# A change to a kernel

A Trainium2 kernel in raw Bass. Each change is traced through the code before it is run; then its result is given, and at the end why.

## The inputs

From the reference program:

~~~python
kernel_name = 'mk_cond_seq_d4_seqx_r4_a05c5b'
~~~

The reference program's inputs, by name, type and shape:

~~~text
x: float32 [4, 512, 512]
cond_2048: float32 [4, 512]
pos_BxS: int32 [4, 512]
mask_1x1xSxS_ff0: float32 [1, 1, 512, 512]
L0_cond_W_ada: float32 [1024, 512]
L0_cond_b_ada: float32 [1024]
L0_cond_Wq: float32 [512, 512]
L0_cond_Wkd: float32 [128, 512]
L0_cond_Wku: float32 [128, 128]
L0_cond_Wvu: float32 [128, 128]
L0_cond_Wo: float32 [512, 512]
L1_cond_ln1_w: float32 [512]
L1_cond_ln1_tw: float32 [512, 512]
L1_cond_ln2_w: float32 [512]
L1_cond_ln2_tw: float32 [512, 512]
L1_cond_Wq: float32 [512, 512]
L1_cond_Wk: float32 [64, 512]
L1_cond_Wv: float32 [64, 512]
L1_cond_Wo: float32 [512, 512]
L1_cond_Wg: float32 [2048, 512]
L1_cond_Wu: float32 [2048, 512]
L1_cond_Wd: float32 [512, 2048]
L2_cond_Wqkv: float32 [1536, 512]
L2_cond_q_bias: float32 [512]
L2_cond_v_bias: float32 [512]
L2_cond_scale_mul_log: float32 [1, 16, 1, 1]
L2_cond_Wproj: float32 [512, 512]
L2_cond_bproj: float32 [512]
L2_cond_Wada: float32 [3072, 512]
L2_cond_bada: float32 [3072]
L2_cond_Wfc1: float32 [2048, 512]
L2_cond_bfc1: float32 [2048]
L2_cond_Wfc2: float32 [512, 2048]
L2_cond_bfc2: float32 [512]
L3_cond_W1: float32 [8, 64, 256]
L3_cond_b1: float32 [8, 256]
L3_cond_W2: float32 [8, 256, 64]
L3_cond_b2: float32 [8, 64]
L3_cond_emb_W: float32 [512, 1024]
L3_cond_emb_b: float32 [1024]
L3_cond_ln_g: float32 [512]
L3_cond_ln_b: float32 [512]
L3_cond_out_W: float32 [512, 512]
L3_cond_out_b: float32 [512]
~~~

## The kernel

This version passes the check below. Parts that the changes do not touch are left out, as marked.

~~~python
from contextlib import ExitStack
import numpy as np
# ... lines 3 to 8 stand in the diff
AX_X = mybir.AxisListType.X
P = 128
B, T, D = 4, 512, 512
C = D // P
TT = T // P
HID = 2048
HC = 256
NCH = HID // HC
# ... lines 17 to 19 left out
class Step:
    n = {}
    def pe(self, k, e, b, at): pass
    def act(self, k, e, b, at): pass
    def dve(self, k, e, b, at): pass
    def pool(self, k, e, b, at): pass
def start_wait(k, e, at, *names):
    for name in names:
# ... lines 28 to 38 stand in the diff
        start_wait(k, e, at, "act", "dve", "pool")
        if not s.rms:
            for c in range(C):
                mm = e.matmul(k.bank(0), k.ones[:], s.src(b, c), start=c == 0, stop=c == C - 1)
            mm.then_inc(k.done["pe"], 1)
        for c in range(C):
            e.wait_ge(k.done["act"], at["act"] + c + 1)
            mm = e.matmul(k.bank(1), k.ones[:], k.t1[:, c, :], start=c == 0, stop=c == C - 1)
# ... lines 47 to 67 stand in the diff
            if not s.rms:
                e.wait_ge(k.done["dve"], at["dve"] + c + 1)
            e.activation(k.t1[:, c, :], s.centred(k, b, c), ACT.Square).then_inc(k.done["act"], 1)
        e.wait_ge(k.done["pe"], at["pe"] + s.n["pe"])
        e.activation(k.sd[:], k.bank(1), ACT.Sqrt, bias=s.eps, scale=1.0)\
            .then_inc(k.done["act"], 1)
# ... lines 74 to 85 stand in the diff
    def __init__(s, groups, mats, put_act, put_dve, width=T, only=None, load=None):
        s.groups, s.mats, s.put_act, s.put_dve, s.width, s.only = groups, mats, put_act, put_dve, width, only
        s.load = load
        to_act = [s.by(g) == "act" for g in range(groups)]
        s.n = {"pe": groups, "act": sum(to_act), "dve": groups - sum(to_act)}
# ... lines 91 to 94 left out
    def pe(s, k, e, b, at):
        start_wait(k, e, at, "act", "dve", "pool")
        if s.load is not None:
            e.wait_ge(*s.load)
        for g in range(s.groups):
# ... lines 100 to 102 left out
            mats = s.mats(b, g)
            for i, (lhsT, rhs) in enumerate(mats):
                mm = e.matmul(k.bank(g % 4)[:, 0:s.width], lhsT, rhs,
                              start=i == 0, stop=i == len(mats) - 1)
            mm.then_inc(k.done["pe"], 1)
    def act(s, k, e, b, at):
        if s.n["act"]:
            start_wait(k, e, at, "act", "dve", "pe", "pool")
        for g in range(s.groups):
            if s.by(g) == "act":
                e.wait_ge(k.done["pe"], at["pe"] + g + 1)
                s.put_act(e, b, g, k.bank(g % 4)[:, 0:s.width]).then_inc(k.done["act"], 1)
    def dve(s, k, e, b, at):
        if s.n["dve"]:
            start_wait(k, e, at, "act", "dve", "pe", "pool")
        for g in range(s.groups):
            if s.by(g) == "dve":
                e.wait_ge(k.done["pe"], at["pe"] + g + 1)
                s.put_dve(e, b, g, k.bank(g % 4)[:, 0:s.width]).then_inc(k.done["dve"], 1)
class Rope(Step):
    def __init__(s, tiles, perm, cos, sin):
        s.tiles, s.perm, s.cos, s.sin = tiles, perm, cos, sin
        s.n = {"pe": len(tiles), "dve": 2 * len(tiles), "pool": len(tiles)}
    def pe(s, k, e, b, at):
        start_wait(k, e, at, "act", "dve", "pool")
        for g, z in enumerate(s.tiles):
            if g >= 4:
                e.wait_ge(k.done["dve"], at["dve"] + g - 3)
            e.matmul(k.bank(g % 4), s.perm, z, start=True, stop=True).then_inc(k.done["pe"], 1)
    def dve(s, k, e, b, at):
        start_wait(k, e, at, "act", "dve", "pe", "pool")
        for g in range(len(s.tiles)):
            e.wait_ge(k.done["pe"], at["pe"] + g + 1)
            e.tensor_tensor(k.ropet[:, g, :], k.bank(g % 4), s.sin, ALU.mult).then_inc(k.done["dve"], 1)
        for g, z in enumerate(s.tiles):
            e.wait_ge(k.done["dve"], at["dve"] + g + 1)
            e.wait_ge(k.done["pool"], at["pool"] + g + 1)
            e.tensor_tensor(z, z, k.ropet[:, g, :], ALU.add).then_inc(k.done["dve"], 1)
    def pool(s, k, e, b, at):
        start_wait(k, e, at, "act", "dve", "pe", "pool")
        for g, z in enumerate(s.tiles):
            e.wait_ge(k.done["pe"], at["pe"] + g + 1)
            e.tensor_tensor(z, z, s.cos, ALU.mult).then_inc(k.done["pool"], 1)
class Angles(Step):
# ... lines 147 to 152 left out
    def dve(s, k, e, b, at):
        start_wait(k, e, at, "act", "dve", "pe", "pool")
        done = [0]
        def inc(ins):
            done[0] += 1
            ins.then_inc(k.done["dve"], 1)
# ... lines 159 to 163 left out
        for src, parts, out in ((ang, (s.C1, s.C2, s.C3), k.sint), (r, (s.C1, s.C2), k.cost)):
            inc(e.tensor_scalar(kk, src, 1 / (2 * np.pi), s.MAGIC, ALU.mult, ALU.add))
            inc(e.tensor_scalar(kk, kk, s.MAGIC, None, ALU.subtract))
            for part in parts:
                inc(e.scalar_tensor_tensor(out=r, in0=kk, scalar=-part, in1=src, op0=ALU.mult, op1=ALU.add))
                src = r
# ... lines 170 to 173 left out
    def act(s, k, e, b, at):
        start_wait(k, e, at, "act", "dve", "pe", "pool")
        e.wait_ge(k.done["dve"], at["dve"] + s.n["dve"])
        e.activation(k.sinr[:], k.sint, ACT.Sin).then_inc(k.done["act"], 1)
        e.activation(k.cosr[:], k.cost, ACT.Sin).then_inc(k.done["act"], 1)
class Sign(Step):
    n = {"dve": 1}
    def dve(s, k, e, b, at):
        start_wait(k, e, at, "act", "dve", "pe", "pool")
        e.tensor_scalar(k.sinr[:], k.sinr[:], k.sign[:, 0:1], None, ALU.mult).then_inc(k.done["dve"], 1)
class QKNorm(Step):
# ... lines 185 to 197 left out
    def act(s, k, e, b, at):
        start_wait(k, e, at, "act", "dve", "pe", "pool")
        for g in range(2 * C + 1):
            if g < 2 * C:
                if g >= 4:
                    e.wait_ge(k.done["pe"], at["pe"] + g - 3)
                e.activation(k.t1[:, g % 4, :], s.tile(k, g), ACT.Square).then_inc(k.done["act"], 1)
            if g >= 1:
# ... lines 206 to 209 left out
                e.activation(k.ropet[:, f % 4, :], k.bank(f % 4), ACT.Sqrt).then_inc(k.done["act"], 1)
    def dve(s, k, e, b, at):
        start_wait(k, e, at, "act", "dve", "pe", "pool")
        for g in range(2 * C):
# ... lines 214 to 220 left out
            scale = k.smul[:, g:g + 1] if g < C else 1.0
            e.scalar_tensor_tensor(out=z, in0=z, scalar=scale, in1=r, op0=ALU.mult, op1=ALU.mult)\
                .then_inc(k.done["dve"], 1)
class Attention(Step):
    def __init__(s, H, q_of, k_of, v_of, dv, bias_loaded, tiles_of):
        s.bias_loaded, biased = bias_loaded, bias_loaded is not None
        s.H, s.q_of, s.k_of, s.v_of, s.dv, s.biased, s.tiles_of = H, q_of, k_of, v_of, dv, biased, tiles_of
        s.U = TT * H
        s.pe_order, s.act_order, s.dve_order = [], [], []
        for t in range(s.U + 8):
            if t < s.U:
                s.pe_order.append(("scores", t))
                s.dve_order.append(("max", t))
                s.act_order.append(("exp", t))
            if 0 <= t - 2 < s.U:
                s.pe_order.append(("turn", t - 2))
                (s.act_order if t % 2 == 0 else s.dve_order).append(("copy", t - 2))
            if 0 <= t - 3 < s.U:
                s.pe_order.append(("values", t - 3))
            if t >= 4 and (t - 4) % H == H - 1 and t - 4 < s.U:
                s.dve_order += [("recip", (t - 4) // H), ("norm", (t - 4) // H)]
            if t >= 6 and (t - 6) % H == H - 1 and t - 6 < s.U:
                s.pe_order.append(("outturn", (t - 6) // H))
                s.act_order.append(("outcopy", (t - 6) // H))
        s.i = {}
        for name, order in (("pe", s.pe_order), ("act", s.act_order), ("dve", s.dve_order)):
            for n, op in enumerate(order):
                s.i[op] = (name, n + 1)
        s.n = {"pe": len(s.pe_order), "act": len(s.act_order), "dve": len(s.dve_order)}
    def wait(s, k, e, at, kind, index):
        name, n = s.i[(kind, index)]
        e.wait_ge(k.done[name], at[name] + n)
    def S(s, k, u):
# ... lines 254 to 256 left out
    def pe(s, k, e, b, at):
        start_wait(k, e, at, "act", "dve", "pool")
        for kind, u in s.pe_order:
            if kind == "scores":
                if u >= 3:
                    s.wait(k, e, at, "max" if s.biased else "exp", u - 3)
                i, h = u // s.H, u % s.H
                mm = e.matmul(s.S(k, u), s.q_of(h, i), s.k_of(h, s.tiles_of(i)), start=True, stop=True)
            elif kind == "turn":
                s.wait(k, e, at, "exp", u)
                if u >= 2:
                    s.wait(k, e, at, "copy", u - 2)
                for j in range(s.tiles_of(u // s.H)):
                    mm = e.transpose(k.bank(3 + u % 2)[:, j * P:(j + 1) * P],
                                     k.Pb[:, u % 3, j * P:(j + 1) * P], k.ident[:])
            elif kind == "values":
                i, h = u // s.H, u % s.H
                s.wait(k, e, at, "copy", u)
                if h == 0 and i >= 2:
                    s.wait(k, e, at, "norm", i - 2)
                n = s.tiles_of(i)
                for j in range(n):
                    mm = e.matmul(s.O(k, i)[:, h * s.dv:(h + 1) * s.dv],
                                  k.PT[:, u % 3, j * P:(j + 1) * P], s.v_of(h, j),
                                  start=j == 0, stop=j == n - 1)
            else:
                s.wait(k, e, at, "norm", u)
                if u >= 1:
                    s.wait(k, e, at, "outcopy", u - 1)
                for c in range(C):
                    mm = e.transpose(k.bank(7)[:, c * P:(c + 1) * P],
                                     k.hN[:, u, c * P:(c + 1) * P], k.ident[:])
            mm.then_inc(k.done["pe"], 1)
    def dve(s, k, e, b, at):
        start_wait(k, e, at, "act", "dve", "pe", "pool")
        for kind, u in s.dve_order:
            if kind == "max":
                s.wait(k, e, at, "scores", u)
                if u >= 3:
                    s.wait(k, e, at, "turn", u - 3)
                    s.wait(k, e, at, "exp", u - 3)
                w = P * s.tiles_of(u // s.H)
                if s.biased:
                    e.wait_ge(s.bias_loaded, 16)
                    ins = e.tensor_tensor_reduce(k.Pb[:, u % 3, 0:w], s.S(k, u), k.bias[:, u // s.H, 0:w],
                                                 -1.0, 3.0e38, ALU.add, ALU.min, k.nmax[:, u:u + 1])
                else:
                    ins = e.tensor_reduce(k.nmax[:, u:u + 1], s.S(k, u), AX_X, ALU.max, negate=True)
            elif kind == "copy":
                s.wait(k, e, at, "turn", u)
                if u >= 3:
                    s.wait(k, e, at, "values", u - 3)
                w = P * s.tiles_of(u // s.H)
                ins = e.tensor_copy(k.PT[:, u % 3, 0:w], k.bank(3 + u % 2)[:, 0:w])
            elif kind == "recip":
                s.wait(k, e, at, "exp", u * s.H + s.H - 1)
                ins = e.reciprocal(k.rsum[:, u * s.H:(u + 1) * s.H], k.sums[:, u * s.H:(u + 1) * s.H])
            else:
                s.wait(k, e, at, "recip", u)
                s.wait(k, e, at, "values", u * s.H + s.H - 1)
                ins = e.tensor_tensor(
                    k.hN[:, u, :].rearrange("p (h d) -> p h d", h=s.H),
                    s.O(k, u).rearrange("p (h d) -> p h d", h=s.H),
                    k.rsum[:, u * s.H:(u + 1) * s.H].unsqueeze(2).to_broadcast([P, s.H, s.dv]), ALU.mult)
            ins.then_inc(k.done["dve"], 1)
    def act(s, k, e, b, at):
        start_wait(k, e, at, "act", "dve", "pe", "pool")
        for kind, u in s.act_order:
            if kind == "exp":
                s.wait(k, e, at, "max", u)
                w = P * s.tiles_of(u // s.H)
                src = k.Pb[:, u % 3, 0:w] if s.biased else s.S(k, u)
                if not s.biased and u >= 3:
                    s.wait(k, e, at, "turn", u - 3)
                ins = e.activation(k.Pb[:, u % 3, 0:w], src, ACT.Exp, bias=k.nmax[:, u:u + 1],
                                   scale=-1.0 if s.biased else 1.0, accum_out=k.sums[:, u:u + 1])
            elif kind == "copy":
                s.wait(k, e, at, "turn", u)
                if u >= 3:
                    s.wait(k, e, at, "values", u - 3)
                w = P * s.tiles_of(u // s.H)
                ins = e.activation(k.PT[:, u % 3, 0:w], k.bank(3 + u % 2)[:, 0:w], ACT.Copy)
            else:
                s.wait(k, e, at, "outturn", u)
# ... lines 341 to 395 stand in the diff
    ctx = ExitStack()
    with ctx:
        def sb(name, shape, dt=F32):
            return ctx.enter_context(nc.sbuf_tensor("sb_" + name, shape, dt))
        def sem(name):
            return ctx.enter_context(nc.semaphore(name))
        k = Kit()
# ... lines 403 to 423 stand in the diff
        k.ones = sb("ones", [P, P])
        perm = sb("perm", [P, 2, P])
        k.blockones = sb("blockones", [P, P])
        k.freq = sb("freq", [P, 1])
        k.sign = sb("sign", [P, 1])
        k.nmax = sb("nmax", [P, 64])
        k.sums = sb("sums", [P, 64])
        k.rsum = sb("rsum", [P, 64])
        k.smul = sb("smul", [P, C])
        cond = sb("cond", [P, 2, C, B])
        ADA = 48
        mod = sb("mod", [P, ADA, B])
        modb = sb("modb", [P, ADA])
        cols = sb("cols", [P, 80])
# ... lines 438 to 444 stand in the diff
        l_w = [sem(f"l_w{i}") for i in range(4)]
        l_bias = [sem(f"l_bias{i}") for i in range(2)]
        k.l_pos = sem("l_pos")
        l_vb = sem("l_vb")
        l_m = [sem(f"l_m{i}") for i in range(2)]
        s_zero = sem("s_zero")
# ... lines 451 to 457 stand in the diff
        R = lambda i, c: k.R[:, i, c, :]
        COLS = [("L1_cond_ln1_w", 4), ("L1_cond_ln2_w", 4), ("L2_cond_q_bias", 4), ("L2_cond_bproj", 4),
                ("L2_cond_bfc1", 16), ("L2_cond_bfc2", 4), ("L3_cond_b1", 16), ("L3_cond_b2", 4),
                ("L3_cond_ln_g", 4), ("L3_cond_ln_b", 4), ("L3_cond_out_b", 4)]
        col, o = {}, 0
        for name, n in COLS:
            col[name] = cols[:, o:o + n]
# ... lines 465 to 467 left out
        def view(w, base, width, n=C):
            return w[:, base:base + n * width].rearrange("p (c m) -> p c m", c=n)
        wq0, wkd, wo0 = view(W0, 0, D), view(W0, 2048, P), view(W0, 2560, D)
        wku, wvu = W0[:, 4608:5120], W0[:, 5120:5248]
        wq1, wk1, wv1, wo1 = view(W1, 0, D), view(W1, 2048, P), view(W1, 2560, 64), view(W1, 2816, D)
        wqkv2, wo2 = view(W0, 0, 3 * D), view(W0, 6144, D)
        w1e, w2e = view(W1, 0, P, ET), view(W1, 2048, P, ET)
        wout3 = view(W1, 4096, D)
        def rows(name):
            return a[name].rearrange("(c p) m -> p c m", p=P)
        def copies(dst, scale=lambda g: 1.0, bias=None):
            def put_act(e, b, g, bank):
                if bias is None:
                    return e.activation(dst(b, g), bank, ACT.Copy, scale=scale(g))
# ... lines 482 to 486 left out
        def residual(bias=None, gamma=None):
# ... lines 488 to 498 left out
        class Ada(Step):
            n = {"pe": 12}
            def pe(s, k, e, b, at):
                e.wait_ge(l_cond, 16)
                for j in range(12):
                    if j == 4:
                        e.wait_ge(k.done["dve"], 2)
                    e.wait_ge(l_m[j % 2], 16 * (j // 2 + 1))
                    w = k.WM[:, j % 2, 0:C * D].rearrange("p (c m) -> p c m", c=C)
                    for t in range(4):
                        for c in range(C):
                            mm = e.matmul(k.bank(0)[:, 4 * (4 * j + t):4 * (4 * j + t) + 4],
                                          w[:, c, t * P:(t + 1) * P], cond[:, int(j >= 4), c, :],
                                          start=c == 0, stop=c == C - 1)
                    mm.then_inc(k.done["pe"], 1)
            def act(s, k, e, b, at):
                e.wait_ge(l_cond, 16)
                e.activation(cond[:, 1, :, :], cond[:, 0, :, :], ACT.Silu).then_inc(k.done["act"], 1)
                e.wait_ge(l_const, 16 * n_const)
                e.activation(k.smul[:], k.smul[:], ACT.Exp).then_inc(k.done["act"], 1)
            def dve(s, k, e, b, at):
                e.memset(eps5[:], 1e-5).then_inc(k.done["dve"], 1)
                e.wait_ge(k.done["act"], 1)
                e.memset(eps6[:], 1e-6).then_inc(k.done["dve"], 1)
        Ada.n = {"pe": 12, "act": 2, "dve": 2}
        class Mods(Step):
            n = {"dve": 13}
            def dve(s, k, e, b, at):
                done = [0]
                def inc(ins):
                    done[0] += 1
                    ins.then_inc(k.done["dve"], 1)
# ... lines 531 to 537 left out
                for t0, n in ((0, 4), (8, 8), (24, 8), (40, 4)):
                    m = mod[:, t0:t0 + n, :]
                    inc(e.tensor_scalar(m, m, 1.0, None, ALU.add))
                inc(e.tensor_tensor(comb[:, 0], mod[:, 8:12, :], wide(col["L1_cond_ln1_w"]), ALU.mult))
                inc(e.tensor_tensor(comb[:, 1], mod[:, 12:16, :], wide(col["L1_cond_ln2_w"]), ALU.mult))
                inc(e.tensor_tensor(comb[:, 2], mod[:, 20:24, :], wide(col["L2_cond_bfc2"]), ALU.mult))
                inc(e.tensor_tensor(comb[:, 5], mod[:, 16:20, :], wide(col["L2_cond_bproj"]), ALU.mult))
                inc(e.tensor_tensor(comb[:, 3], mod[:, 40:44, :], wide(col["L3_cond_ln_g"]), ALU.mult))
                inc(e.tensor_tensor(comb[:, 4], mod[:, 40:44, :], wide(col["L3_cond_ln_b"]), ALU.mult))
                inc(e.tensor_tensor(comb[:, 4], comb[:, 4], mod[:, 44:48, :], ALU.add))
                assert done[0] == s.n["dve"], done
        v0 = k.R[:, 2, :, 0:P]
        v1 = k.R[:, 2, :, 0:64]
        v2 = k.R[:, 2, :, :]
        def attention(H, dv, khead, vhead, v, bias_loaded, tiles_of):
            d = D // H
            per = P // d
            return Attention(
                H,
                lambda h, i: k.R[d * (h % per):d * (h % per + 1), 0, h // per, i * P:(i + 1) * P],
                lambda h, n: k.R[d * (h % per):d * (h % per + 1), 1, khead(h), 0:n * P],
                lambda h, j: v[:, j, dv * vhead(h):dv * (vhead(h) + 1)], dv, bias_loaded, tiles_of)
        all_tiles = lambda i: TT
        def kv0(b, g):
            if g < C:
# ... lines 563 to 569 stand in the diff
                           lambda g: float(1 / np.sqrt(np.float32(32))) if g < C else 1.0), load=(l_w[0], 80)),
            Linear(C, kv0, *copies(lambda b, g: R(1, g))),
            Linear(TT, lambda b, g: kv0(b, g + C), *copies(lambda b, g: v0[:, g, :]), width=P),
            Rope([R(0, c) for c in range(C)], perm[:, 0, :], k.cosr[:], k.sinr[:]),
            Rope([R(1, c) for c in range(C)], perm[:, 0, :], k.cosr[:], k.sinr[:]),
            attention(16, 32, lambda h: h // 4, lambda h: h // 4, v0, l_bias[0], lambda i: i + 1),
# ... lines 576 to 582 stand in the diff
                   *copies(lambda b, g: R(1, 0))),
            Linear(TT, lambda b, g: [(k.hN[:, c, g * P:(g + 1) * P], wv1[:, c, :]) for c in range(C)],
                   *copies(lambda b, g: v1[:, g, :]), width=64),
            Rope([R(0, c) for c in range(C)], perm[:, 1, :], k.cosr[:], k.sinr[:]),
            Rope([R(1, 0)], perm[:, 1, :], k.cosr[:], k.sinr[:]),
# ... lines 588 to 594 stand in the diff
                start_wait(k, e, at, "act", "dve", "pe", "pool")
                e.wait_ge(l_vb, 16)
                for j in range(TT):
                    e.tensor_tensor(v2[:, j, :], v2[:, j, :], vbias, ALU.add).then_inc(k.done["pool"], 1)
        class ProjBias(Step):
            n = {"act": C}
            def act(s, k, e, b, at):
                start_wait(k, e, at, "act", "dve", "pe", "pool")
                for c in range(C):
# ... lines 604 to 610 stand in the diff
            Linear(C, lambda b, g: dense(wqkv2, hsrc)(b, g + C), *copies(lambda b, g: R(1, g))),
            Linear(TT, lambda b, g: [(k.hN[:, c, g * P:(g + 1) * P], wqkv2[:, c, 2 * D:3 * D])
                                     for c in range(C)],
                   *copies(lambda b, g: v2[:, g, :])),
            ValueBias(),
            QKNorm(),
            attention(16, 32, lambda h: h // 4, lambda h: h, v2, l_bias[1], all_tiles),
# ... lines 618 to 624 stand in the diff
            return e.activation(hide[:, g, :], bank, ACT.Gelu, bias=gelu_bias[:, g:g + 1], scale=1.0)
        layer3 = [
            Linear(ET, lambda b, g: [(w1e[:, g, :], k.xs(b, g // 4))], gelu_put, None, only="act",
# ... lines 628 to 646 stand in the diff
            starts.append(dict(total))
# ... lines 648 to 655 stand in the diff
        def wait_all(e, p):
            for name in NAMES:
                if starts[p][name]:
                    e.wait_ge(k.done[name], starts[p][name])
        def engine(e, name, first, last):
            for (stages, looped), start in list(zip(phases, starts))[first:last]:
                if not any(st.n.get(name, 0) or st.n == {} for st in stages):
                    continue
                per = {n: sum(st.n.get(n, 0) for st in stages) for n in NAMES}
                def body(b):
                    at = {n: start[n] + (b * per[n] if looped else 0) for n in NAMES}
                    for st in stages:
                        PICK[name](st)(k, e, b, at)
                        at = {n: at[n] + st.n.get(n, 0) for n in NAMES}
                if looped:
                    for b in range(B):
# ... lines 672 to 674 left out
        def run_pool(e, first, last):
            engine(e, "pool", first, last)
        block = ctx.enter_context(nc.Block())
        @block.sync
        def _(e):
# ... lines 680 to 683 left out
            for name, count in blocks:
                for j in range(count):
                    if n >= 2:
                        e.wait_ge(k.done["pe"], n - 1)
                    e.dma_start(k.WM[:, n % 2, 0:C * D].rearrange("p (c m) -> p c m", c=C),
                                rows(name)[:, :, j * D:(j + 1) * D]).then_inc(l_m[n % 2], 16)
                    n += 1
                    if n == 1:
                        for c in range(C):
                            e.dma_start(x[:, c, :, :], a["x"][c * P:(c + 1) * P]).then_inc(l_x, 16)
            def wait_phase(p):
# ... lines 695 to 713 stand in the diff
                per = {n: sum(st.n.get(n, 0) for st in layer3) for n in NAMES}
                e.wait_ge(k.done["dve"], starts[L3P]["dve"] + (b + 1) * per["dve"])
                e.dma_start(out[:, :, one(b), :], x[:, :, one(b), :]).then_inc(s_out, 16)
            e.wait_ge(s_out, 16 * B)
        @block.gpsimd
        def _(e):
# ... lines 720 to 727 left out
            for name, _ in COLS:
                e.dma_start(col[name], a[name]).then_inc(l_const, 16)
# ... lines 730 to 734 left out
            e.dma_start(k.bias[:], a["mask0"].rearrange("(i p) t -> p i t", p=P)).then_inc(l_bias[0], 16)
            for dst, name in ((wq0, "L0_cond_Wq"), (wkd, "L0_cond_Wkd"), (wo0, "L0_cond_Wo")):
                e.dma_start(dst, rows(name)).then_inc(l_w[0], 16)
            e.dma_start(wku, a["L0_cond_Wku"]).then_inc(l_w[0], 16)
            e.dma_start(wvu, a["L0_cond_Wvu"]).then_inc(l_w[0], 16)
            for dst, name in ((wq1, "L1_cond_Wq"), (wk1, "L1_cond_Wk"), (wv1, "L1_cond_Wv"), (wo1, "L1_cond_Wo")):
                e.dma_start(dst, rows(name)).then_inc(l_w[1], 16)
            run_pool(e, 0, L1P)
# ... lines 743 to 752 stand in the diff
                src1 = a["L3_cond_W1"].rearrange("(q h) l (t f) -> h l q t f", h=2, t=2)[half]
                dst1 = w1e[64 * half:64 * half + 64].rearrange("l (q h t) f -> l q h t f", h=2, t=2)[:, :, half]
                src2 = a["L3_cond_W2"].rearrange("(q h) (t p) l -> h p q t l", h=2, t=2)[half]
                dst2 = w2e.rearrange("p (q h t) l -> p q h t l", h=2, t=2)[:, :, half, :,
                                                                          64 * half:64 * half + 64]
                for q in range(4):
# ... lines 759 to 769 stand in the diff
            e.wait_ge(l_x, 16 * C)
            e.wait_ge(l_const, 16 * n_const)
            engine(e, "pe", 1, len(phases))
        @block.vector
        def _(e):
            engine(e, "dve", 0, 1)
            e.wait_ge(l_x, 16 * C)
            engine(e, "dve", 1, len(phases))
        @block.scalar
        def _(e):
            engine(e, "act", 0, 1)
            e.wait_ge(l_x, 16 * C)
            engine(e, "act", 1, len(phases))
def _layout(inputs):
    g = {n: np.asarray(v) for n, v in inputs.items()}
    T_ = lambda w: np.ascontiguousarray(w.T)
    column = lambda v: np.ascontiguousarray(v.reshape(-1, P).T)
    o = {"x": np.ascontiguousarray(g["x"].transpose(2, 0, 1)), "condT": T_(g["cond_2048"]),
         "pos": g["pos_BxS"], "mask": np.ascontiguousarray(g["mask_1x1xSxS_ff0"][0, 0])}
    for n in ("L0_cond_W_ada", "L0_cond_Wq", "L0_cond_Wkd", "L0_cond_Wvu", "L0_cond_Wo", "L1_cond_ln1_tw",
              "L1_cond_ln2_tw", "L1_cond_Wq", "L1_cond_Wv", "L1_cond_Wo", "L1_cond_Wg", "L1_cond_Wu",
              "L1_cond_Wd", "L2_cond_Wqkv", "L2_cond_Wproj", "L2_cond_Wada", "L2_cond_Wfc1", "L2_cond_Wfc2"):
# ... lines 792 to 803 left out
def _constants():
# ... lines 805 to 819 left out
    hidden = (np.abs(i[None] - i[:, None]) > 64) & ~(i % 64 == 0)[None] | (i[None] // P > i[:, None] // P)
# ... lines 821 to 834 left out
~~~

## The check

Each version is built for the chip and then run in the instruction-level simulator with its race detector on. The run must end, and the outputs must be finite and agree with the reference within bounds. A version can fail by a data race, a semaphore race, a deadlock, NaN or inf, wrong values, a read of memory that it has not written, or a refusal by the build. The simulator fills memory that was never written with NaN and refuses most reads of bytes that still belong to an earlier tile.

## Change 1, to the kernel above

~~~diff
--- before.py
+++ after.py
@@ -3,6 +3,7 @@
 import concourse.bass as bass
 from concourse import mybir
 F32 = mybir.dt.float32
+F32R = mybir.dt.float32r
 I32 = mybir.dt.int32
 ALU = mybir.AluOpType
 ACT = mybir.ActivationFunctionType
@@ -28,11 +29,12 @@
         if not (isinstance(at[name], int) and at[name] == 0):
             e.wait_ge(k.done[name], at[name])
 class Norm(Step):
-    def __init__(s, src, out, A, Bias, eps, rms=False, func=None, extra=None):
-        s.src, s.out, s.A, s.Bias, s.eps, s.rms, s.extra = src, out, A, Bias, eps, rms, extra
+    def __init__(s, src, A, Bias, eps, rms=False, func=None, pair=None, extra=None):
+        s.src, s.A, s.Bias, s.eps, s.rms, s.pair, s.extra = src, A, Bias, eps, rms, pair, extra
         s.func = func or ACT.Identity
-        m = 0 if rms else 1
-        s.n = {"pe": 1 + m, "dve": m * C + 1 + C, "act": C + 1 + m * C + (C if extra is not None else 0)}
+        s.m = 0 if rms else 1
+        s.n = {"pe": 1 + s.m, "dve": s.m * C + 1 + C + (C if pair else 0),
+               "act": C + 1 + s.m * C + (C if pair else 0) + (C if extra else 0)}
     def centred(s, k, b, c):
         return s.src(b, c) if s.rms else k.hN[:, c, :]
     def pe(s, k, e, b, at):
@@ -47,21 +49,25 @@
         mm.then_inc(k.done["pe"], 1)
     def dve(s, k, e, b, at):
         start_wait(k, e, at, "act", "dve", "pe", "pool")
-        n = 0
+        n = s.m * C
         if not s.rms:
             e.wait_ge(k.done["pe"], at["pe"] + 1)
             for c in range(C):
                 e.tensor_tensor(k.hN[:, c, :], s.src(b, c), k.bank(0), ALU.subtract)\
                     .then_inc(k.done["dve"], 1)
-            n = C
         e.wait_ge(k.done["act"], at["act"] + C + 1)
         e.reciprocal(k.rstd[:], k.sd[:]).then_inc(k.done["dve"], 1)
         e.wait_ge(k.done["dve"], at["dve"] + n + 1)
         for c in range(C):
-            out = s.out(b, c) if s.rms else k.hN[:, c, :]
-            e.scalar_tensor_tensor(out=out, in0=s.centred(k, b, c), scalar=s.A(b, c),
+            e.scalar_tensor_tensor(out=k.hN[:, c, :], in0=s.centred(k, b, c), scalar=s.A(b, c),
                                    in1=k.rstd[:], op0=ALU.mult, op1=ALU.mult)\
                 .then_inc(k.done["dve"], 1)
+        if s.pair:
+            for c in range(C):
+                e.wait_ge(k.done["act"], at["act"] + C + 1 + s.m * C + c + 1)
+                high = s.pair[0](b, c).bitcast(F32)
+                e.tensor_tensor(s.pair[1](b, c), k.hN[:, c, :], high, ALU.subtract)\
+                    .then_inc(k.done["dve"], 1)
     def act(s, k, e, b, at):
         start_wait(k, e, at, "act", "dve", "pe", "pool")
         for c in range(C):
@@ -74,12 +80,18 @@
         if not s.rms:
             for c in range(C):
                 e.wait_ge(k.done["dve"], at["dve"] + C + 1 + c + 1)
-                e.activation(s.out(b, c), k.hN[:, c, :], s.func, bias=s.Bias(b, c), scale=1.0)\
+                e.activation(k.hN[:, c, :], k.hN[:, c, :], s.func, bias=s.Bias(b, c), scale=1.0)\
                     .then_inc(k.done["act"], 1)
+        if s.pair:
+            for c in range(C):
+                if s.rms:
+                    e.wait_ge(k.done["dve"], at["dve"] + 1 + c + 1)
+                else:
+                    e.wait_ge(k.done["act"], at["act"] + C + 1 + c + 1)
+                e.activation(s.pair[0](b, c), k.hN[:, c, :], ACT.Copy).then_inc(k.done["act"], 1)
         if s.extra is not None:
+            e.wait_ge(k.done["dve"], at["dve"] + s.m * C + 1 + C)
             for c in range(C):
-                if c == 0:
-                    e.wait_ge(k.done["dve"], at["dve"] + s.n["dve"])
                 e.activation(s.src(b, c), s.src(b, c), ACT.Identity, bias=s.extra(b, c), scale=1.0)\
                     .then_inc(k.done["act"], 1)
 class Linear(Step):
@@ -341,55 +353,136 @@
                 ins = e.activation(k.t1[:, :, u * P:(u + 1) * P],
                                    k.bank(7).rearrange("p (c q) -> p c q", c=C), ACT.Copy)
             ins.then_inc(k.done["act"], 1)
-class MlpChunk(Step):
-    def __init__(s, j, slot, gated, load, hbias=None, gamma=None):
-        s.j, s.slot, s.gated, s.load, s.hbias, s.gamma = j, slot, gated, load, hbias, gamma
+class Ordered(Step):
+    def number(s, orders):
+        s.orders = orders
+        s.i = {op: (name, n + 1) for name, order in orders.items() for n, op in enumerate(order)}
+        s.n = {name: len(order) for name, order in orders.items()}
+    def wait(s, k, e, at, kind, index):
+        name, n = s.i[(kind, index)]
+        e.wait_ge(k.done[name], at[name] + n)
+def three(wh, wl, xh, xl):
+    return [(wh, xh), (wh, xl), (wl, xh)]
+class Mlp(Ordered):
+    def __init__(s, gated, pieces, loaded, hbias=None, gamma=None):
+        s.gated, s.pieces, s.loaded, s.hbias, s.gamma = gated, pieces, loaded, hbias, gamma
+        s.S = NCH * B
         s.ups = 2 if gated else 1
-        s.n = {"pe": 2 * s.ups + C, "act": 2, "dve": (2 if gated else 0) + C}
+        pe, act, dve = [], [], []
+        for p in range(len(pieces)):
+            dve += [("high", p), ("low", p)]
+        for st in range(s.S + 1):
+            if st < s.S:
+                pe += [("up", (st, t, w)) for t in range(2) for w in range(s.ups)]
+                for t in range(2):
+                    act.append(("act", (st, t)))
+                    if gated:
+                        dve.append(("gate", (st, t)))
+                    act.append(("hidden high", (st, t)))
+                    dve.append(("hidden low", (st, t)))
+                j, b = divmod(st, B)
+                if j + 1 < NCH and b in (1, 2):
+                    for p in range(len(pieces)):
+                        if b == 1 + p % 2:
+                            dve += [("high", (j + 1) * len(pieces) + p), ("low", (j + 1) * len(pieces) + p)]
+            if st >= 1:
+                pe += [("down", (st - 1, m)) for m in range(C)]
+                dve += [("add", (st - 1, m)) for m in range(C)]
+        s.number({"pe": pe, "act": act, "dve": dve})
+    def split_free(s, k, e, at, n):
+        j = n // len(s.pieces)
+        if j >= 2:
+            s.wait(k, e, at, "down", ((j - 1) * B - 1, C - 1))
     def pe(s, k, e, b, at):
         start_wait(k, e, at, "act", "dve", "pool")
-        e.wait_ge(*s.load)
-        up = k.WM[:, s.slot, 0:C * s.ups * HC].rearrange("p (c m) -> p c m", c=C)
-        down = k.WM[:, s.slot, 2 * C * HC:2 * C * HC + 2 * D].rearrange("p (t m) -> p t m", t=2)
-        for t in range(2):
-            for w in range(s.ups):
-                for c in range(C):
-                    mm = e.matmul(k.bank(s.ups * t + w), up[:, c, w * HC + t * P:w * HC + (t + 1) * P],
-                                  k.h2(b, c), start=c == 0, stop=c == C - 1)
+        for kind, index in s.orders["pe"]:
+            if kind == "up":
+                st, t, w = index
+                j, q = divmod(st, B)
+                if q == 0 and t == 0 and w == 0:
+                    s.wait(k, e, at, "low", (j + 1) * len(s.pieces) - 1)
+                if st >= 1:
+                    s.wait(k, e, at, "gate" if s.gated else "act", (st - 1, t))
+                    if not s.gated:
+                        s.wait(k, e, at, "hidden high", (st - 1, t))
+                mats = [m for c in range(C) for m in
+                        three(*[s.up(v, j % 2, c, w, t) for v in range(2)], k.HH(q, c), k.HL(q, c))]
+                for i, (lhsT, rhs) in enumerate(mats):
+                    mm = e.matmul(k.bank(s.ups * t + w), lhsT, rhs, start=i == 0, stop=i == len(mats) - 1)
                 mm.then_inc(k.done["pe"], 1)
-        for t in range(2):
-            if s.gated:
-                e.wait_ge(k.done["dve"], at["dve"] + t + 1)
             else:
-                e.wait_ge(k.done["act"], at["act"] + t + 1)
-            for m in range(C):
-                mm = e.matmul(k.bank(4 + m), down[:, t, m * P:(m + 1) * P], k.hid[:, t, :],
-                              start=t == 0, stop=t == 1)
-                if t == 1:
-                    mm.then_inc(k.done["pe"], 1)
+                st, m = index
+                j = st // B
+                if m == 0:
+                    s.wait(k, e, at, "hidden low", (st, 1))
+                if st >= 1:
+                    s.wait(k, e, at, "add", (st - 1, m))
+                mats = [mt for t in range(2) for mt in
+                        three(*[s.down(v, j % 2, t, m) for v in range(2)],
+                              k.hidH[:, st % 2, t, :], k.hidL[:, st % 2, t, :])]
+                for i, (lhsT, rhs) in enumerate(mats):
+                    mm = e.matmul(k.bank(4 + m), lhsT, rhs, start=i == 0, stop=i == len(mats) - 1)
+                mm.then_inc(k.done["pe"], 1)
     def act(s, k, e, b, at):
         start_wait(k, e, at, "act", "dve", "pe", "pool")
-        for t in range(2):
-            e.wait_ge(k.done["pe"], at["pe"] + s.ups * t + 1)
-            if s.gated:
-                e.activation(k.sg[:, t, :], k.bank(2 * t), ACT.Silu).then_inc(k.done["act"], 1)
+        for kind, (st, t) in s.orders["act"]:
+            if kind == "act":
+                s.wait(k, e, at, "up", (st, t, 0))
+                if st >= 2:
+                    s.wait(k, e, at, "hidden low", (st - 2, t))
+                if s.gated:
+                    if st >= 1:
+                        s.wait(k, e, at, "gate", (st - 1, t))
+                    ins = e.activation(k.t1[:, t, :], k.bank(2 * t), ACT.Silu)
+                else:
+                    ins = e.activation(k.hN[:, 2 * (st % 2) + t, :], k.bank(t), ACT.Gelu_apprx_tanh,
+                                       bias=s.hbias[:, 2 * (st // B) + t:2 * (st // B) + t + 1], scale=1.0)
             else:
-                e.activation(k.hid[:, t, :], k.bank(t), ACT.Gelu_apprx_tanh,
-                             bias=s.hbias[:, 2 * s.j + t:2 * s.j + t + 1], scale=1.0)\
-                    .then_inc(k.done["act"], 1)
+                s.wait(k, e, at, "gate" if s.gated else "act", (st, t))
+                if st >= 2:
+                    s.wait(k, e, at, "down", (st - 2, C - 1))
+                ins = e.activation(k.hidH[:, st % 2, t, :], k.hN[:, 2 * (st % 2) + t, :], ACT.Copy)
+            ins.then_inc(k.done["act"], 1)
     def dve(s, k, e, b, at):
         start_wait(k, e, at, "act", "dve", "pe", "pool")
-        if s.gated:
-            for t in range(2):
-                e.wait_ge(k.done["act"], at["act"] + t + 1)
-                e.wait_ge(k.done["pe"], at["pe"] + 2 * t + 2)
-                e.tensor_tensor(k.hid[:, t, :], k.sg[:, t, :], k.bank(2 * t + 1), ALU.mult)\
-                    .then_inc(k.done["dve"], 1)
-        for m in range(C):
-            e.wait_ge(k.done["pe"], at["pe"] + 2 * s.ups + m + 1)
-            e.scalar_tensor_tensor(out=k.xs(b, m), in0=k.bank(4 + m),
-                                   scalar=1.0 if s.gamma is None else s.gamma(b, m),
-                                   in1=k.xs(b, m), op0=ALU.mult, op1=ALU.add).then_inc(k.done["dve"], 1)
+        for kind, index in s.orders["dve"]:
+            if kind == "high":
+                sem, value = s.loaded(index)
+                e.wait_ge(sem, value)
+                s.split_free(k, e, at, index)
+                j, p = divmod(index, len(s.pieces))
+                o, w = s.pieces[p]
+                ins = e.tensor_copy(k.Wsplit[0][:, j % 2, o:o + w], k.staged(index, w))
+            elif kind == "low":
+                s.wait(k, e, at, "high", index)
+                j, p = divmod(index, len(s.pieces))
+                o, w = s.pieces[p]
+                ins = e.tensor_tensor(k.Wsplit[1][:, j % 2, o:o + w], k.staged(index, w),
+                                      k.Wsplit[0][:, j % 2, o:o + w].bitcast(F32), ALU.subtract)
+            elif kind == "gate":
+                st, t = index
+                s.wait(k, e, at, "act", index)
+                s.wait(k, e, at, "up", (st, t, 1))
+                if st >= 2:
+                    s.wait(k, e, at, "hidden high", (st - 2, t))
+                ins = e.tensor_tensor(k.hN[:, 2 * (st % 2) + t, :], k.t1[:, t, :], k.bank(2 * t + 1), ALU.mult)
+            elif kind == "hidden low":
+                st, t = index
+                s.wait(k, e, at, "hidden high", index)
+                if st >= 2:
+                    s.wait(k, e, at, "down", (st - 2, C - 1))
+                ins = e.tensor_tensor(k.hidL[:, st % 2, t, :], k.hN[:, 2 * (st % 2) + t, :],
+                                      k.hidH[:, st % 2, t, :].bitcast(F32), ALU.subtract)
+            else:
+                st, m = index
+                q = st % B
+                s.wait(k, e, at, "down", index)
+                if st >= B:
+                    s.wait(k, e, at, "add", (st - B, m))
+                ins = e.scalar_tensor_tensor(out=k.xs(q, m), in0=k.bank(4 + m),
+                                             scalar=1.0 if s.gamma is None else s.gamma(q, m),
+                                             in1=k.xs(q, m), op0=ALU.mult, op1=ALU.add)
+            ins.then_inc(k.done["dve"], 1)
 class Kit:
     pass
 def conditioned_stack(nc, a, out):
@@ -403,21 +496,31 @@
         psum = ctx.enter_context(nc.psum_tensor("banks", [P, 8, 512], F32))
         k.bank = lambda i: psum[:, i, :]
         x = sb("x", [P, C, B, T])
-        k.R = sb("R", [P, 4, C, T])
         k.hN = sb("hN", [P, C, T])
         k.t1 = sb("t1", [P, C, T])
         k.sd = sb("sd", [P, T])
         k.rstd = sb("rstd", [P, T])
-        k.Pb = sb("Pb", [P, 3, T])
-        k.PT = sb("PT", [P, 3, T])
-        W0 = sb("W0", [P, C * 2048])
-        W1 = sb("W1", [P, C * 1536])
-        k.WM = sb("WM", [P, 2, 3072])
-        k.hid = sb("hid", [P, 2, T])
-        k.sg = sb("sg", [P, 2, T])
-        k.bias = sb("bias", [P, TT, T])
+        k.WM = sb("WM", [P, 2, 2048])
         k.cosr = sb("cos", [P, T])
         k.sinr = sb("sin", [P, T])
+        with ExitStack() as shared:
+            def over(name, shape, dt=F32):
+                return shared.enter_context(nc.sbuf_tensor("sb_" + name, shape, dt))
+            k.R = over("R", [P, 4, C, T])
+            k.Pb = over("Pb", [P, 3, T])
+            k.PT = over("PT", [P, 3, T])
+            W0 = over("W0", [P, C * 2048])
+            W1 = over("W1", [P, C * 1536])
+            k.bias = over("bias", [P, TT, T])
+            vb = over("vb", [P, T])
+        with ExitStack() as shared:
+            Hs = [over(f"H{i}", [P, C, B, T], F32R) for i in range(2)]
+            k.Wsplit = [over(f"Ws{i}", [P, 2, 3072], F32R) for i in range(2)]
+            k.hidH = over("hidH", [P, 2, 2, T], F32R)
+            k.hidL = over("hidL", [P, 2, 2, T], F32R)
+        k.HH = lambda b, c: Hs[0][:, c, b, :]
+        k.HL = lambda b, c: Hs[1][:, c, b, :]
+        k.staged = lambda n, w: k.WM[:, n % 2, 0:w]
         k.cost, k.sint = k.PT[:, 0, :], k.PT[:, 1, :]
         k.pos = k.bias[:, :, :].bitcast(I32)
         k.ident = sb("ident", [P, P])
@@ -438,7 +541,7 @@
         eps5 = sb("eps5", [P, 1])
         eps6 = sb("eps6", [P, 1])
         comb = sb("comb", [P, 6, C, B])
-        vbias = k.sg[:, 0, :]
+        vbias = vb[:]
         k.ropet = k.R[:, 3, :, :]
         k.done = {n: sem(n + "_done") for n in NAMES}
         l_x, l_const, l_cond = sem("l_x"), sem("l_const"), sem("l_cond")
@@ -451,7 +554,6 @@
         s_out = sem("s_out")
         one = lambda b: bass.ds(b, 1)
         k.xs = lambda b, c: x[:, c, one(b), :].rearrange("p o t -> p (o t)")
-        k.h2 = lambda b, c: k.R[:, c, one(b), :].rearrange("p o t -> p (o t)")
         modc = lambda tile: (lambda b, c: mod[:, tile + c, one(b)])
         combc = lambda i: (lambda b, c: comb[:, i, c, one(b)])
         hN = lambda b, c: k.hN[:, c, :]
@@ -563,7 +665,7 @@
                 return [(wku[:, g * P:(g + 1) * P], R(3, 0))]
             return [(R(3, 0)[:, (g - C) * P:(g - C + 1) * P], wvu)]
         layer0 = [
-            Norm(k.xs, hN, modc(0), modc(4), eps5[:, 0:1]),
+            Norm(k.xs, modc(0), modc(4), eps5[:, 0:1]),
             Linear(C + 1, lambda b, g: dense(wq0, hsrc)(b, g) if g < C else
                    [(wkd[:, c, :], hsrc(c)) for c in range(C)],
                    *copies(lambda b, g: R(0, g) if g < C else R(3, 0),
@@ -576,7 +678,7 @@
             Linear(C, dense(wo0, asrc), *residual(), only="dve"),
         ]
         layer1a = [
-            Norm(k.xs, hN, combc(0), None, eps6[:, 0:1], rms=True),
+            Norm(k.xs, combc(0), None, eps6[:, 0:1], rms=True),
             Angles(), Sign(),
             Linear(C, dense(wq1, hsrc), *copies(lambda b, g: R(0, g), lambda g: 0.125), load=(l_w[1], 64)),
             Linear(1, lambda b, g: [(wk1[:, c, :], hsrc(c)) for c in range(C)],
@@ -588,7 +690,7 @@
             attention(8, 64, lambda h: 0, lambda h: 0, v1, None, all_tiles),
             Linear(C, dense(wo1, asrc), *residual(), only="dve"),
         ]
-        norm1b = [Norm(k.xs, k.h2, combc(1), None, eps6[:, 0:1], rms=True)]
+        norm1b = [Norm(k.xs, combc(1), None, eps6[:, 0:1], rms=True, pair=(k.HH, k.HL))]
         class ValueBias(Step):
             n = {"pool": TT}
             def pool(s, k, e, b, at):
@@ -604,7 +706,7 @@
                     e.activation(k.xs(b, c), k.xs(b, c), ACT.Identity, bias=combc(5)(b, c), scale=1.0)\
                         .then_inc(k.done["act"], 1)
         layer2a = [
-            Norm(k.xs, hN, modc(24), modc(32), eps6[:, 0:1]),
+            Norm(k.xs, modc(24), modc(32), eps6[:, 0:1]),
             Linear(C, dense(wqkv2, hsrc), *copies(lambda b, g: R(0, g),
                                                   bias=lambda g: col["L2_cond_q_bias"][:, g:g + 1]),
                    load=(l_w[2], 32)),
@@ -618,7 +720,7 @@
             Linear(C, dense(wo2, asrc), *residual(gamma=modc(16)), only="dve"),
             ProjBias(),
         ]
-        norm2b = [Norm(k.xs, k.h2, modc(28), modc(36), eps6[:, 0:1], extra=combc(2))]
+        norm2b = [Norm(k.xs, modc(28), modc(36), eps6[:, 0:1], pair=(k.HH, k.HL), extra=combc(2))]
         hide = k.R[:, :, :, :].rearrange("p a c t -> p (a c) t")
         gelu_bias = col["L3_cond_b1"]
         def gelu_put(e, b, g, bank):
@@ -628,19 +730,28 @@
                    load=(l_w[3], 16 * 17)),
             Linear(C, lambda b, g: [(w2e[:, 4 * g + i, :], hide[:, 4 * g + i, :]) for i in range(4)],
                    *copies(hN, bias=lambda g: col["L3_cond_b2"][:, g:g + 1])),
-            Norm(hN, hN, combc(3), combc(4), eps5[:, 0:1], func=ACT.Silu),
+            Norm(hN, combc(3), combc(4), eps5[:, 0:1], func=ACT.Silu),
             Linear(C, dense(wout3, hsrc), *residual(lambda g: col["L3_cond_out_b"][:, g:g + 1]), only="dve"),
         ]
+        l_m_at, seen = {1: [], 2: []}, [16 * 6, 16 * 6]
+        for layer, loads in ((1, [2, 1] * NCH), (2, [2] * NCH)):
+            for n, m in enumerate(loads):
+                seen[n % 2] += 16 * m
+                l_m_at[layer].append(seen[n % 2])
+        def up(layer_ups):
+            return lambda v, slot, c, w, t: k.Wsplit[v][:, slot, (c * layer_ups + w) * HC + t * P:
+                                                        (c * layer_ups + w) * HC + (t + 1) * P]
+        def down(base):
+            return lambda v, slot, t, m: k.Wsplit[v][:, slot, base + t * D + m * P:base + t * D + (m + 1) * P]
         phases = [([Ada(), Mods()], False), (layer0, True), (layer1a, True), (norm1b, True)]
-        for j in range(NCH):
-            n = 12 + j
-            phases.append(([MlpChunk(j, n % 2, True, (l_m[n % 2], 16 * (n // 2 + 1) if n < 12 else
-                                                     16 * 6 + 48 * ((n - 12) // 2 + 1)))], True))
+        mlp1 = Mlp(True, [(0, 2 * C * HC), (2 * C * HC, 2 * D)], loaded=lambda n: (l_m[n % 2], l_m_at[1][n]))
+        mlp2 = Mlp(False, [(0, 2 * C * HC)], loaded=lambda n: (l_m[n % 2], l_m_at[2][n]),
+                   hbias=col["L2_cond_bfc1"], gamma=modc(20))
+        mlp1.up, mlp1.down = up(2), down(2 * C * HC)
+        mlp2.up, mlp2.down = up(1), down(C * HC)
+        phases.append(([mlp1], False))
         phases += [(layer2a, True), (norm2b, True)]
-        base2 = 16 * 6 + 48 * (NCH // 2)
-        for j in range(NCH):
-            phases.append(([MlpChunk(j, j % 2, False, (l_m[j % 2], base2 + 32 * (j // 2 + 1)),
-                                     col["L2_cond_bfc1"], modc(20))], True))
+        phases.append(([mlp2], False))
         phases.append((layer3, True))
         starts, total = [], dict.fromkeys(NAMES, 0)
         for stages, looped in phases:
@@ -648,8 +759,7 @@
             for n in NAMES:
                 total[n] += (B if looped else 1) * sum(st.n.get(n, 0) for st in stages)
         starts.append(dict(total))
-        FIRST1, FIRST2 = 4, 4 + NCH + 2
-        L0P, L1P, L2P, L3P = 1, 2, 4 + NCH, len(phases) - 1
+        L1P, M1P, L2P, M2P, L3P = 2, 4, 5, 7, 8
         PICK = {"pe": lambda st: st.pe, "act": lambda st: st.act, "dve": lambda st: st.dve,
                 "pool": lambda st: st.pool}
         n_const = 8 + len(COLS) + len(MODB) + 1
@@ -695,19 +805,30 @@
                 for name in NAMES:
                     if starts[p][name]:
                         e.wait_ge(k.done[name], starts[p][name])
+            def slot_free(stage, phase, n):
+                name, i = stage.i[("low", n - 2)]
+                e.wait_ge(k.done[name], starts[phase][name] + i)
             for j in range(NCH):
-                e.wait_ge(k.done["pe"], 12 if j < 2 else starts[FIRST1 + j - 1]["pe"])
-                up = k.WM[:, j % 2, 0:2 * C * HC].rearrange("p (c w m) -> p c w m", c=C, w=2)
+                if j == 0:
+                    e.wait_ge(k.done["pe"], 12)
+                else:
+                    slot_free(mlp1, M1P, 2 * j)
+                wup = k.WM[:, 0, :].rearrange("p (c w m) -> p c w m", c=C, w=2)
                 for w, name in enumerate(("L1_cond_Wg", "L1_cond_Wu")):
-                    e.dma_start(up[:, :, w, :], rows(name)[:, :, j * HC:(j + 1) * HC]).then_inc(l_m[j % 2], 16)
-                e.dma_start(k.WM[:, j % 2, 2 * C * HC:2 * C * HC + 2 * D].rearrange("p (t m) -> p t m", t=2),
-                            rows("L1_cond_Wd")[:, 2 * j:2 * j + 2, :]).then_inc(l_m[j % 2], 16)
+                    e.dma_start(wup[:, :, w, :], rows(name)[:, :, j * HC:(j + 1) * HC]).then_inc(l_m[0], 16)
+                if j:
+                    slot_free(mlp1, M1P, 2 * j + 1)
+                e.dma_start(k.WM[:, 1, 0:2 * D].rearrange("p (t m) -> p t m", t=2),
+                            rows("L1_cond_Wd")[:, 2 * j:2 * j + 2, :]).then_inc(l_m[1], 16)
             for j in range(NCH):
-                e.wait_ge(k.done["pe"], starts[FIRST1 + NCH - 1 + j]["pe"] if j < 2 else
-                          starts[FIRST2 + j - 1]["pe"])
+                if j < 2:
+                    name, i = mlp1.i[("low", 2 * NCH - 2 + j)]
+                    e.wait_ge(k.done[name], starts[M1P][name] + i)
+                else:
+                    slot_free(mlp2, M2P, j)
                 e.dma_start(k.WM[:, j % 2, 0:C * HC].rearrange("p (c m) -> p c m", c=C),
                             rows("L2_cond_Wfc1")[:, :, j * HC:(j + 1) * HC]).then_inc(l_m[j % 2], 16)
-                e.dma_start(k.WM[:, j % 2, 2 * C * HC:2 * C * HC + 2 * D].rearrange("p (t m) -> p t m", t=2),
+                e.dma_start(k.WM[:, j % 2, C * HC:C * HC + 2 * D].rearrange("p (t m) -> p t m", t=2),
                             rows("L2_cond_Wfc2")[:, 2 * j:2 * j + 2, :]).then_inc(l_m[j % 2], 16)
             wait_phase(L3P)
             with e.Fori(0, B) as b:
@@ -743,10 +864,15 @@
             wait_all(e, L1P)
             e.dma_start(k.pos, a["pos"].rearrange("b t -> (b t)").partition_broadcast(P)
                         .rearrange("p (b t) -> p b t", b=B)).then_inc(k.l_pos, 16)
+            run_pool(e, L1P, L2P)
+            wait_all(e, L2P)
             e.dma_start(wqkv2, rows("L2_cond_Wqkv")).then_inc(l_w[2], 16)
             e.dma_start(wo2, rows("L2_cond_Wproj")).then_inc(l_w[2], 16)
-            run_pool(e, L1P, L1P + 1)
-            wait_all(e, L1P + 1)
+            e.dma_start(k.bias[:], a["mask"].rearrange("(i p) t -> p i t", p=P)).then_inc(l_bias[1], 16)
+            e.dma_start(vbias, a["L2_cond_v_bias"].rearrange("o d -> (o d)").partition_broadcast(P))\
+                .then_inc(l_vb, 16)
+            run_pool(e, L2P, L3P)
+            wait_all(e, L3P)
             e.memset(W1[:, 0:4096], 0.0).then_inc(s_zero, 1)
             e.wait_ge(s_zero, 2)
             for half in range(2):
@@ -759,11 +885,7 @@
                     e.dma_start(dst1[:, q], src1[:, q]).then_inc(l_w[3], 16)
                     e.dma_start(dst2[:, q], src2[:, q]).then_inc(l_w[3], 16)
             e.dma_start(wout3, rows("L3_cond_out_W")).then_inc(l_w[3], 16)
-            e.dma_start(k.bias[:], a["mask"].rearrange("(i p) t -> p i t", p=P)).then_inc(l_bias[1], 16)
-            wait_all(e, L2P)
-            e.dma_start(vbias, a["L2_cond_v_bias"].rearrange("o d -> (o d)").partition_broadcast(P))\
-                .then_inc(l_vb, 16)
-            run_pool(e, L1P + 1, len(phases))
+            run_pool(e, L3P, len(phases))
         @block.tensor
         def _(e):
             engine(e, "pe", 0, 1)
~~~

### Trace

1. Hunks in order.
 - `F32R` is added.
 - `Norm` always writes `k.hN`; `pair` adds C Act copies (high) and C DVE subtracts (low); the `extra` wait changes.
 - `MlpChunk` becomes `Mlp`: banks 0-3 and 4-7, hN, t1, hidH/hidL, Wsplit, step-wise orders.
 - Allocation: WM shrinks to [P, 2, 2048]; R, Pb, PT, W0, W1, bias, vb move into one `ExitStack`; H0, H1, Ws0, Ws1, hidH, hidL into a second.
 - `vbias` becomes `vb`; `k.h2` goes.
 - Norm call sites lose `out`; norm1b and norm2b gain `pair`.
 - Phases become 9, with new `l_m_at` values.
 - Sync staging waits on "low" ops.
 - Gpsimd loads move behind `wait_all(e, L2P)` and `wait_all(e, L3P)`.

2. Norm counts. For norm1b (rms) C=4: pe 1, dve 0+1+4+4=9, act 4+1+0+4=9. The copy waits dve `at+1+c+1`, after reciprocal and product c. The subtract waits act `at+4+1+0+c+1`, the matching copy. For norm2b: dve 4+1+4+4=13, act 5+4+4+4=17; the copy waits act `at+5+c+1`, the Identity of the same c. `extra` waits dve `at+4+1+4`=9, which follows every read of x by the DVE (subtracts 1-4). The Act engine's own Squares read hN there. The counts agree.

3. Is a weight slot overwritten early? `split_free` for j>=2 waits "down" of step (j-1)*4-1. For j=2 that is step 3, the last user of slot 0. "high" for chunk 2 stands in the DVE order in steps 5 and 6, while down step 3 is issued at st=4 on PE, so no cycle appears. "up" at q=0 waits "low" (j+1)*pieces-1: for j=7, index 15 of 16. The DVE semaphore at that value covers all earlier highs and lows in the queue.

4. Staging semaphores. After Ada both l_m stand at 96. Layer 1: l_m[0] rises 32 per chunk (128, 160, ..., 352), l_m[1] 16 per chunk (112, ..., 224). Layer 2 adds 32 per load, to 480 and 352. Each reload waits `("low", n - 2)`, and that low waits on the previous full count, so increments of different loads do not mix. Widths: 2048 for gate and up, 1024 for down, 1024+1024 for fc1 and fc2; all fit WM's 2048.

5. Hidden tiles and banks. For st=2 the Act copy into hidH[0] waits "down" of step 0; hidL likewise. gate st=2 rewrites hN[0+t] after "hidden high" 0, and "hidden low" 0 stands earlier on the same DVE; is program order enough there? The printed chain also runs through down 0 and add 0: the DVE waits on down 0 in iteration 1, and PE's down waits "hidden low" (0,1). Bank 2t+1 is reused after "gate" of st-1. Closed.

6. Where do the two overlays sit? Each is opened by `with ExitStack() as shared:` and closed at the end of its own block. Sizes per partition: the first is 32768+6144+6144+32768+24576+8192+2048=112640 bytes; the second 65536+49152+8192+8192=131072. Leaving a context frees the tensor, which is how the second lands on the first. Without reuse, 73728 (x, hN, t1, sd, rstd, WM, cos, sin) +112640+131072=317440 would exceed the roughly 208 KiB that the Trainium skill's SBUF page gives as usable.

7. What is allocated after the second block closes? `k.ident = sb("ident", [P, P])`, then `k.ones`, `perm`, `k.blockones`, freq, sign, nmax, sums, rsum, smul, cond, mod, modb, cols, eps, comb. The 131072 bytes are free again at that point. Nothing printed reserves them: no `sb` spans the overlay. With the same reuse as between the two groups, ident takes bytes 0-511 of the region, ones 512-1023, perm 1024-2047. That is exactly R[:, 0, 0, :], and the first 2 KiB of H0. blockones to comb then fall into R[:, 0, 1, :] and R[:, 0, 2, :].

8. First collision, layer 0, b=0. The norm reads ones correctly. The first `Linear` writes `R(0, g)` for g=0..3. R(0,0) overwrites ident, ones and perm; its write waits `at["pe"] + 1`, and PE has already finished the norm's matmuls, so that overwrite is ordered. Values are already ruined, since `perm` now holds queries.

9. `Rope([R(0, c) for c in range(C)], perm[:, 0, :], ...)` next. PE issues four matmuls g=0..3, all reading `s.perm`; `if g >= 4` is never true, so no wait stands between them. Past its start wait, gpsimd waits only `at["pe"] + g + 1` and, at g=0, writes `z`=R(0,0) in place. perm[:, 0, :] is bytes 1024-1535 of that row. After matmul 0 has finished, gpsimd may write these bytes while matmuls 1-3 still read them. Does any wait order the two? PE has only its start wait, and before its g=0 write gpsimd has no wait for PE count at+4. Nothing orders them. It is a data race on SBUF.

10. Later damage: the attention transposes read `k.ident`, and `nmax`, `sums` and mod lie inside R too, so wrong results follow as well. Could NaN come sooner? R(0,0) is fully written before Rope and finite, so nothing forces it before step 9.

11. Moved loads. wqkv2, wo2, mask and vbias come after `wait_all(e, L2P)`, so H, Ws and hid are no longer in use; layer 3's weights wait for L3P. These close. F32R matmul operands are written by Act and DVE into F32R tensors, read back through `bitcast(F32)`; the Trainium skill does not say more on that.

12. Ranking. The overlay region is released before the permanent constants are allocated. The earliest unordered access is Rope's matmul read of perm against gpsimd's in-place write of R(0,0). Wrong values would come only at the final comparison. A refusal is the remaining alternative, if the allocator treats freed space otherwise. The forecast is a failure by a data race.

Verdict before the run: it fails with a data race (chance of passing: 10 in 100).

### Result

The version read memory that it had not written, or went out of bounds.

~~~text
RuntimeError: Attempt to read data for sbuf tensor sb_perm (id: 29) accessed memory that's potentially conflicting with
  - sb_R (line 508, 
~~~

## Trying a fix

Step 7 found it: `sb_perm` (id 29) is placed on freed bytes of `sb_R` (line 508; the message is cut after that). The second overlay must stay allocated while `ident` to `comb` are placed; being the larger, it covers both.

~~~diff
--- before.py
+++ after.py
@@ -514,9 +514,8 @@
             k.bias = over("bias", [P, TT, T])
             vb = over("vb", [P, T])
-        with ExitStack() as shared:
-            Hs = [over(f"H{i}", [P, C, B, T], F32R) for i in range(2)]
-            k.Wsplit = [over(f"Ws{i}", [P, 2, 3072], F32R) for i in range(2)]
-            k.hidH = over("hidH", [P, 2, 2, T], F32R)
-            k.hidL = over("hidL", [P, 2, 2, T], F32R)
+        Hs = [sb(f"H{i}", [P, C, B, T], F32R) for i in range(2)]
+        k.Wsplit = [sb(f"Ws{i}", [P, 2, 3072], F32R) for i in range(2)]
+        k.hidH = sb("hidH", [P, 2, 2, T], F32R)
+        k.hidL = sb("hidL", [P, 2, 2, T], F32R)
         k.HH = lambda b, c: Hs[0][:, c, b, :]
         k.HL = lambda b, c: Hs[1][:, c, b, :]
~~~

Entered on `ctx`, the second group holds its 131072 bytes, so the constants start beyond both overlays. The total is 73728 + 131072 + 5152 = 209952 bytes, under the limit of about 208 KiB with about 3 KB for padding. The counts do not change. A fault in the `Mlp` waits, the F32R split or the later reuse of the region may still show, because the first run stopped early; the recounted waits look closed, so a pass is likely. Chance of passing: 83 in 100.

The patched version passed the check.

The pass confirms that keeping the second group on `ctx` cures the fault: the constants now lie beyond both overlays, which still share bytes. Nothing of the change is given up, and no wait is added. The first overlay is still closed before `ident` is placed, so safety rests on 112640 being less than 131072; growth past that would expose its tail. The pass does not test that margin, and the patched version was not run on a chip.

## Why change 1 failed

The simulator refuses most reads of bytes that have since been stored under another tensor's name. Closing an allocation scope gives its bytes to whatever is allocated next, so two tensors may share bytes only if neither is read after the other has been written there, unless the bytes that it reads have been written again under its own name in between. The check's list and the run give the rule. Before the change the printed working tensors were entered by `sb` on `ctx` and stayed allocated to the end, so no constant could land on them.

On a chip, by the code, the queries would stand where the permutation matrix should be; the failing version was not run there.

The trace in hindsight. Steps 6 to 8 reach the true cause, and their byte sums recount correctly. The ranking in step 12 went wrong: it forecasts the race of step 9 as the failure and leaves a refusal as "the remaining alternative". The trace weighed a refusal only by the allocator, not by the read of overwritten bytes.

The printed waits put the refused read first. Gpsimd's in-place write waits `at["pe"] + g + 1`, so for g=0 it follows the first Rope matmul. That matmul already reads `perm`, on bytes whose values step 8 calls "already ruined", and its start wait puts it after the `Linear` that stored them. Such a read is on the printed list of failures and needs no missing order.

The race against matmuls 1 to 3 is unordered in the printed waits, but no run shows it. The patched version lacks it, as `perm` no longer overlaps `R`.

To carry over. When tensors are overlaid by closing an allocation scope early, check that everything long-lived lies outside the bytes that the scope gives back: allocate it before the scope opens, or keep the largest overlay allocated. If not, the first read of a long-lived tensor after its bytes are stored under the other name is in most cases refused by this simulator; here that read comes ahead of the race over the same bytes.
